# A change to a kernel

A Trainium2 kernel in raw Bass. Each change is traced through the code before it is run; then its result is given, and at the end why.

## The inputs

From the reference program:

~~~python
kernel_name = 'mk_flamingo_gated_d4_seqx_r8_c6f1cf'
~~~

The reference program's inputs, by name, type and shape:

~~~text
x: float32 [4, 256, 128]
ctx_1024: float32 [4, 256, 128]
mask_BxSxS2_bk0: bool [4, 256, 256]
g_xattn: float32 [4]
g_ffn: float32 [4]
L0_xattn_Wq: float32 [128, 128]
L0_xattn_Wk: float32 [128, 128]
L0_xattn_Wv: float32 [128, 128]
L0_xattn_Wo: float32 [128, 128]
L0_ffn_W_Q: float32 [128, 128]
L0_ffn_W_K: float32 [128, 128]
L0_ffn_W_O: float32 [128, 128]
L0_ffn_W_inv: float32 [128, 128]
L0_ffn_V_fwd: float32 [8, 128, 64]
L0_ffn_W_fwd: float32 [8, 128, 64]
L0_ffn_U_fwd: float32 [8, 128, 64]
L0_ffn_b_fwd: float32 [8, 128]
L0_ffn_V_inv: float32 [8, 128, 64]
L0_ffn_W_inv_exp: float32 [8, 128, 64]
L0_ffn_U_inv: float32 [8, 128, 64]
L0_ffn_b_inv: float32 [8, 128]
L0_ffn_router_w1: float32 [128, 128]
L0_ffn_router_b1: float32 [128]
L0_ffn_router_w2: float32 [8, 128]
L0_ffn_router_b2: float32 [8]
L0_ffn_alpha_bi: float32 []
L0_ffn_expert_bias: float32 [8]
L1_xattn_Wq: float32 [1024, 128]
L1_xattn_Wkv: float32 [2048, 128]
L1_xattn_Wo: float32 [128, 1024]
L1_xattn_nbias: float32 [1]
L1_ffn_centroids: float32 [8, 128]
L1_ffn_gamma: float32 [8, 128]
L1_ffn_beta: float32 [8, 128]
L1_ffn_W1: float32 [8, 512, 128]
L1_ffn_b1: float32 [8, 512]
L1_ffn_W2: float32 [8, 128, 512]
L1_ffn_b2: float32 [8, 128]
L2_ffn_kernel: float32 [128, 128]
L2_ffn_bias: float32 [128]
L2_ffn_a: float32 [128, 16]
L2_ffn_b: float32 [16, 128]
L3_xattn_ln_l_w: float32 [128]
L3_xattn_ln_l_b: float32 [128]
L3_xattn_ln_c_w: float32 [128]
L3_xattn_ln_c_b: float32 [128]
L3_xattn_Wq: float32 [128, 1024]
L3_xattn_Wkv: float32 [128, 2048]
L3_xattn_Wo: float32 [1024, 128]
L3_xattn_bo: float32 [128]
L3_ffn_gate_w: float32 [8, 128]
L3_ffn_gate_k: float32 [8, 128, 512]
L3_ffn_up_k: float32 [8, 128, 512]
L3_ffn_down_k: float32 [8, 512, 128]
L3_ffn_sh_gate: float32 [128, 256]
L3_ffn_sh_up: float32 [128, 256]
L3_ffn_sh_down: float32 [256, 128]
~~~

## The kernel

This version passes the check below. Parts that the changes do not touch are left out, as marked.

~~~python
from contextlib import ExitStack
import numpy as np
import concourse.bass as bass
from concourse import mybir
F32 = mybir.dt.float32
F32R = mybir.dt.float32r
U8 = mybir.dt.uint8
ALU = mybir.AluOpType
ACT = mybir.ActivationFunctionType
AX = mybir.AxisListType
P = 128
B, S, D = 4, 256, 128
T = B * S
NT = T // P
H = 16
HALF = 512
E = 8
BLK = 32
GH = P // BLK
NG = H // GH
DH8 = D // H
DH = 64
NQ = 4
# ... lines 24 to 43 left out
W_A = 2 * P
W_F0 = 4 * P
W_B = 4 * QW
W_F1 = 1024
W_F3 = 1536
W_SH = 768
NF = 4
class Order:
    def __init__(self, eng, sem):
        self.eng, self.sem = eng, sem
# ... lines 54 to 67 left out
    def wait(self):
        self.eng.wait_ge(self.sem, self.base if self.i is None else self.i * self.per + (self.base + self.local))
    def step(self, ins):
        self.done(ins)
        self.wait()
START = 4
class Signal:
    def __init__(self, sem, per, passes):
        self.sem, self.per, self.passes = sem, per, passes
    def at(self, call, i, k):
        return i * self.per + (call * self.per * self.passes + k + START)
def build(nc, x, ctx_tok, ctx_t, mask, small, wa0, wf0, wb1, wf1, wa2, wb3, wf3, out):
    stack = ExitStack()
    with stack:
        def sb(name, shape, dt=F32):
            return stack.enter_context(nc.sbuf_tensor(name, shape, dt))
        def sem(name):
            return stack.enter_context(nc.semaphore(name))
        sm = sb("small_operands", [P, N_SMALL])
        res = sb("residual", [P, NT, D])
        xn = sb("normed_tokens", [P, NT, D])
# ... lines 89 to 93 left out
        ch = sb("context_t_high", [P, T], F32R)
        cl = sb("context_t_low", [P, T], F32R)
# ... lines 96 to 107 left out
        raw_a = sb("raw_a", [P, E * W_F1])
        raw_b = sb("raw_b", [P, E * W_F3 + W_SH])
        RA0, RF0 = 0, NG * W_A
        RB3 = 0
        RB1, RA2, CAP = 0, NQ * W_B, NQ * W_B + NG * W_A
        cap = raw_b[:, CAP:CAP + B * 2 * S].rearrange("p (b k q) -> p b k q", b=B, k=2)
        NWF, NWR = 8192, 9472
        wf = sb("work", [P, NWF])
        wr = sb("work_split", [P, NWR], F32R)
        def col(name, a=0, n=None):
            at, width = SMALL[name]
            return sm[:, at + a:at + (width if n is None else a + n)]
        ident = col("ident")
        ps = stack.enter_context(nc.psum_tensor("banks", [P, 8, HALF], F32))
        def bank(i, n=1):
# ... lines 123 to 129 left out
        ld = {n: sem("loaded_" + n) for n in ("x", "x1", "ctx_t", "ctx_tok", "small", "rest", "mask", "a0", "f0", "b1", "f1", "a2", "b3", "f3")}
# ... lines 131 to 134 left out
        s_ctx = sem("context_split")
        s_ve = sem("ln_variance_ready")
        s_pow = sem("ln_power_ready")
        s_xn = sem("ln_tile_ready")
        s_xt = sem("ln_half_transposed")
        s_xf = sem("ln_half_copied")
        s_xs = sem("ln_half_split")
# ... lines 142 to 148 left out
        def signals(prefix, passes, **per):
            return {k: Signal(sem(f"{prefix}_{k}"), n, passes) for k, n in per.items()}
        def splits(m):
            return m - (m > 6)
        def norm_sums(dve, order, n, h, src):
# ... lines 154 to 164 left out
            nc.vector.tensor_scalar(z.ve[:, at], z.mv[:, at, 1], EPS, None, ALU.add).then_inc(s_ve, 1)
        def norm_tiles(dve, order, n, h, src, dst):
            z = Z[n == 5]
            at = slice(4 * h, 4 * h + 4)
            dve.wait_ge(s_ve, 2 * n + h + 1)
            dve.wait_ge(s_pow, 2 * n + h + 1)
            order.step(nc.vector.tensor_tensor(rt[:, :], z.rs[:, at], z.rs[:, at], ALU.mult))
            order.step(nc.vector.scalar_tensor_tensor(out=rt[:, :], in0=rt[:, :], scalar=-0.5, in1=z.ve[:, at],
                                                      op0=ALU.mult, op1=ALU.mult))
            order.step(nc.vector.scalar_tensor_tensor(out=z.rs[:, at], in0=rt[:, :], scalar=1.5, in1=z.rs[:, at],
                                                      op0=ALU.add, op1=ALU.mult))
# ... lines 176 to 197 stand in the diff
                    last = nc.tensor.transpose(ps[:, k + h, (t % 4) * P:(t % 4 + 1) * P], src[:, t, :], ident)
                last.then_inc(s_xt, 1)
        def norm_act(act, m, f32=True, high=None, w=None, b=None, k=6):
            for h in range(2):
                act.wait_ge(s_xt, 2 * m + h + 1)
                act.wait_ge(s_xs, 2 * splits(m))
                if f32 and w is None:
# ... lines 205 to 210 left out
        def norm_dve_split(dve, order, m, hi, lo, from_bank=True, k=6):
            for h in range(2):
                dve.wait_ge(s_xf, 2 * m + h + 1)
                src = bank(k + h) if from_bank else half(xf, h)
                if not from_bank:
                    order.step(nc.vector.tensor_copy(half(hi, h), src))
                nc.vector.tensor_tensor(half(lo, h), src, half(hi, h).bitcast(F32), ALU.subtract).then_inc(s_xs, 1)
# ... lines 218 to 231 left out
        def back_half(dve, order, r, n, h, signal=None):
            dve.wait_ge(s_rt, 2 * r + h + 1)
            t = res[:, 4 * h:4 * h + 4, :].rearrange("p t d -> p (t d)")
            ins = nc.vector.scalar_tensor_tensor(out=t, in0=bank(6 + h), scalar=gate[:, n:n + 1], in1=t,
                                                 op0=ALU.mult, op1=ALU.add)
            if signal is None:
                order.step(ins)
            else:
                ins.then_inc(signal, 1)
        A = signals("a", NG, w=2, q=4, hi=4, y=4, km=8, v=2, mx=16, red=16, m2=2, mt=2, yf=2, s=8, p=8, pv=8,
                    raw=2, rt=2, att=2)
# ... lines 243 to 265 left out
        def small_pe(pe, c, m):
            def at(i, name, k):
                pe.wait_ge(A[name].sem, A[name].at(c, i, k))
            def project(i, x, k):
# ... lines 270 to 273 left out
                src = (half(ch, h), half(cl, h)) if k else (half(xh, h), half(xl, h))
                mm3(bank(5), (a_wh[:, k * P:(k + 1) * P], a_wl[:, k * P:(k + 1) * P]), src).then_inc(A["q"].sem, 1)
# ... lines 276 to 356 left out
        def small_act(act, c):
            if c == 0:
                act.wait_ge(s_va, 1)
            else:
                act.wait_ge(ld["ctx_tok"], 16)
# ... lines 362 to 365 left out
            def high(i, x, k, used=True):
# ... lines 367 to 369 left out
                nc.scalar.activation(half(a_hi, k), bank(5), ACT.Copy).then_inc(A["hi"].sem, 1)
            def value_tiles(i, x):
                t = slice(4 * (x % 2), 4 * (x % 2) + 4)
                nc.scalar.activation(a_vg[:, t, :, 0:DH8],
                                     vsrc[:, t, bass.ds((i + x // 2) * BLK, BLK)].rearrange("p t (j d) -> p t j d", j=GH),
                                     ACT.Copy).then_inc(A["v"].sem, 1)
            def slot(i, x, asking, projecting, maxing):
# ... lines 377 to 385 left out
                nc.scalar.activation(half(a_raw, x % 2), bank(4), ACT.Copy).then_inc(A["raw"].sem, 1)
# ... lines 387 to 403 left out
        def small_weights(dve, c, i, raw, r0, loaded=None):
# ... lines 405 to 410 left out
        def small_dve(dve, order, c, raw, r0, before_last=None):
            def at(i, name, k):
                dve.wait_ge(A[name].sem, A[name].at(c, i, k))
            def stack(i, x, k):
                at(i, "hi", 2 * x + k + 1)
                nc.vector.scalar_tensor_tensor(out=half((a_y, a_ky)[k], x % 2), in0=half(a_hi, k).bitcast(F32),
                                               scalar=col(("lo_q", "lo_k")[k]), in1=bank(5),
                                               op0=ALU.mult, op1=ALU.add).then_inc(A["y"].sem, 1)
            def masked_keys(i, x, heads=range(GH)):
                at(i, "y", 2 * x + 2)
                for j in heads:
                    nc.vector.tensor_scalar(half(a_km[j], x % 2), half(a_ky, x % 2).bitcast(F32), col("one_rows"),
                                            col("head", j, 1), ALU.add, ALU.mult).then_inc(A["km"].sem, 1)
# ... lines 424 to 501 left out
        def small_out_act(act):
            for h in range(2):
                act.wait_ge(s_ot, h + 1)
                nc.scalar.activation(half(a_att_t, h), bank(h), ACT.Copy).then_inc(s_oc, 1)
        class Count:
            def __init__(self, name, total):
                self.sem, self.total = sem("w_" + name), total
            def wait(self, eng, c, n):
                if n > 0:
                    eng.wait_ge(self.sem, c * self.total + n)
        NG8 = 8 * NQ
        LAST = NQ - 1
        W = {n: Count(n, t) for n, t in dict(
            w=2 * NQ, qk=NG8, eh=NG8, el=NG8, vp=4 * NQ, va=4 * NQ, s=NG8, y=NG8, p=NG8, ps=NG8, pv=NG8, pvc=4 * NQ,
# ... lines 516 to 522 stand in the diff
        w_side = [t[:, a:a + 4096] for t, a in ((raw_b, 8192), (raw_a, 4096))]
        w_rb = [s[:, 0:2048] for s in w_side]
        w_rows = nc.dram_tensor("reciprocal_rows", (2 * 8, S), F32, kind="Internal").ap()
        w_pv = [[[t[:, a + 512 * k:a + 512 * (k + 1)] for k in range(4)] for t, a in ((wf, 6144), (s, 2048))]
# ... lines 527 to 538 left out
        def wide_pe(pe, c, m, raw, r0):
            def at(name, n):
                W[name].wait(pe, c, n)
            def project(x):
# ... lines 543 to 545 left out
                for n in range(2):
                    w = [t[:, n * QW + p * P:n * QW + (p + 1) * P] for t in w_w[i % 2]]
                    src = (half(ch, h), half(cl, h)) if n else (half(xh, h), half(xl, h))
                    mm3(bank(6 + n), w, src).then_inc(W["qk"].sem, 1)
# ... lines 550 to 607 left out
            def body(i):
                ahead = i < LAST
                for g in range(8):
                    x = 4 * i + g // 2
                    values(8 * i + g)
                    if g < 6 or ahead:
                        scores(8 * i + g + 2)
                    if g == 0:
                        at("va", 4 * i + 4)
                    if g % 2 == 0 and (g < 4 or ahead):
                        if g == 6:
                            at("va", 4 * i + 6)
                        project(x + 2)
                    if g % 2 == 1:
                        denominators(x)
                    if g == 5 and ahead:
                        at("el", 2 * (x + 2) + 2)
# ... lines 625 to 630 stand in the diff
                        output(i - 1, 0)
                    if g == 6 and not ahead:
                        output(i - 1, 1)
                if ahead:
                    if i:
                        output(i - 1, 1)
                    else:
                        at("el", 2 * (4 * i + 5) + 2)
                    for h in range(2):
                        at("acc", 2 * (i - 1) + h + 1)
# ... lines 641 to 655 stand in the diff
            def at(name, n):
                W[name].wait(act, c, n)
            def high(x):
# ... lines 659 to 661 left out
                nc.scalar.activation(half(w_q[0], h), bank(6), ACT.Copy).then_inc(W["eh"].sem, 1)
                at("qk", 2 * x + 2)
                nc.scalar.activation(half(w_k[0], h), bank(7), ACT.Copy).then_inc(W["eh"].sem, 1)
            def sums(x):
                at("pv", 2 * x + 2)
                at("o", 2 * (x // 4 - 2) + x % 2 + 1)
                nc.scalar.activation(w_pv[c][x // 4 % 2][x % 4], bank(4), ACT.Copy).then_inc(W["pvc"].sem, 1)
            def value_tiles(n, k):
# ... lines 670 to 673 left out
                nc.scalar.activation(w_v[:, 2 * m:2 * m + 2, :].rearrange("p t c -> p (t c)"),
                                     bank(k), ACT.Copy).then_inc(W["va"].sem, 1)
# ... lines 676 to 679 left out
            def body(i):
                ahead = i < LAST
                for g in range(8):
                    x = 4 * i + g // 2
                    if g % 2:
                        sums(x)
                    elif g < 4 or ahead:
                        high(x + 2)
                    if g < 6 or ahead:
                        weights(8 * i + g + 2)
                    if ahead and g == 5:
                        value_tiles(4 * i + 4, 6)
                        value_tiles(4 * i + 5, 7)
                if ahead:
                    value_tiles(4 * i + 6, 6)
                    value_tiles(4 * i + 7, 7)
# ... lines 696 to 703 left out
        def wide_pool(pool, c):
            def add(g):
# ... lines 706 to 708 left out
                nc.gpsimd.tensor_tensor(w_ps[g % 2].rearrange("p (h q) -> p h q", h=2), v[:, :, 0, :],
                                        v[:, :, 1, :], ALU.add).then_inc(W["ps"].sem, 1)
# ... lines 711 to 731 left out
        def wide_weights(dve, c, i, raw, r0, loaded=None):
            if loaded is not None:
                dve.wait_ge(loaded, 16)
            wide_weights_high(dve, c, i, raw, r0)
            wide_weights_low(dve, c, i, raw, r0)
        def wide_weights_high(dve, c, i, raw, r0):
            qkv = raw[:, i * W_B + r0:i * W_B + r0 + 3 * QW]
            W["qk"].wait(dve, c, 8 * (i - 1))
            nc.vector.tensor_copy(w_w[i % 2][0], qkv).then_inc(W["w"].sem, 1)
        def wide_weights_low(dve, c, i, raw, r0):
# ... lines 742 to 748 stand in the diff
                h = x % 2
# ... lines 750 to 783 left out
            def add(i, h):
                at("o", 2 * i + h + 1)
                at("acc", 2 * i + h)
                r = xn[:, 4 * h:4 * h + 4, :].rearrange("p t d -> p (t d)")
                nc.vector.tensor_tensor(r, r, bank(6 + h), ALU.add).then_inc(W["acc"].sem, 1)
            def body(i):
                ahead = i < LAST
                for g in range(8):
# ... lines 792 to 797 stand in the diff
                        wide_weights_high(dve, c, i + 1, raw, r0)
                    if g == 3 and ahead:
                        wide_weights_low(dve, c, i + 1, raw, r0)
                    if ahead:
                        if g == 7:
                            reciprocal(i)
                            if i:
                                add(i - 1, 0)
                                add(i - 1, 1)
                    else:
                        if g % 2 == 0 and g:
                            normalise(g // 2 - 1)
                        if g == 4:
# ... lines 811 to 816 stand in the diff
                    add(i, 0)
                    normalise(3)
                    between()
# ... lines 820 to 825 stand in the diff
                body(i)
        def tokens_in(dve, order, n, src, halves=(0, 1)):
            for h in halves:
                r = res[:, 4 * h:4 * h + 4, :].rearrange("p t d -> p (t d)")
                s = src[:, 4 * h:4 * h + 4, :].rearrange("p t d -> p (t d)")
                order.done(nc.vector.scalar_tensor_tensor(out=r, in0=s, scalar=gate[:, n:n + 1], in1=r,
                                                          op0=ALU.mult, op1=ALU.add))
# ... lines 833 to 842 left out
        def split_stack(order, w, at, last=False):
# ... lines 844 to 859 left out
        stk = stk_t[:, :, :]
        s_lg, s_lx, s_le, s_st, s_sk, s_wt = [sem(n) for n in (
# ... lines 862 to 869 left out
        def softmax_act(act, n, scale=1.0, src=lg, dst=ex):
            act.wait_ge(s_lx, n + 1)
            nc.scalar.activation(dst, src, ACT.Exp, scale=scale).then_inc(s_le, 1)
        def logits_pe(src, w, k, at=0, ready=None):
            for t in range(NT):
                if ready is not None and t % 4 == 0:
# ... lines 876 to 889 stand in the diff
        f_c = (wr[:, 4096:5120], wr[:, 5120:6144])
        f_wt = wr[:, 6144:7168]
        f_vw = [(wr[:, 640 * b:640 * b + 256], wr[:, 640 * b + 256:640 * b + 512]) for b in range(4)]
        f_sel = [wr[:, 640 * b + 512:640 * b + 640] for b in range(4)]
        f_cum = wf[:, 0:1024]
        f_xs = [wf[:, 1024 + 512 * k:1536 + 512 * k] for k in range(2)]
        f_z = [wf[:, 2048 + 512 * k:2560 + 512 * k] for k in range(2)]
# ... lines 897 to 905 left out
        def f0_compose_pe(pe):
            for k, n in enumerate(("W_Q", "W_K")):
                nc.tensor.matmul(ps[:, 5, k * P:(k + 1) * P], col("W_inv"), col(n), start=True, stop=True)
            nc.tensor.matmul(ps[:, 5, 2 * P:3 * P], col("W_Q"), col("router_w1"), start=True, stop=True).then_inc(s_fm, 1)
            pe.wait_ge(ld["f0"], 16)
# ... lines 911 to 914 left out
            nc.tensor.matmul(ps[:, 5, 0:P], f_inv[0], col("router_w1"), start=True, stop=True).then_inc(s_fm, 1)
# ... lines 916 to 918 left out
        def f0_compose_act(act):
            act.wait_ge(s_fm, 1)
            nc.scalar.activation(wf[:, 6464:6848], ps[:, 5, 0:3 * P], ACT.Copy).then_inc(s_fd, 1)
            for k in range(2):
                act.wait_ge(s_fm, 2 + k)
                nc.scalar.activation(f_raw[:, :, 0, k * P:(k + 1) * P], bank(k).rearrange("p (k c) -> p k c", k=NKT),
                                     ACT.Copy).then_inc(s_fd, 1)
            act.wait_ge(s_fm, 4)
            nc.scalar.activation(f_r[1], ps[:, 5, 0:P], ACT.Copy).then_inc(s_fd, 1)
            for k in range(2):
                act.wait_ge(s_fm, 5 + k)
                nc.scalar.activation(f_raw[:, :, 1, k * P:(k + 1) * P], bank(2 + k).rearrange("p (k c) -> p k c", k=NKT),
                                     ACT.Copy).then_inc(s_fd, 1)
        def f0_pe(pe, m):
# ... lines 933 to 963 left out
            def body(i, ahead):
                for n in range(4):
                    out(i, n)
                    if n < 2 or ahead:
                        products(i, n + 2)
                        routed(i, n + 2)
# ... lines 970 to 974 left out
            pe.wait_ge(s_wt, 1)
# ... lines 976 to 982 left out
        def f0_act(act):
            for br in range(2):
                act.wait_ge(s_fp, br + 1)
                nc.scalar.activation(f_h[br], bank(2 * br, 2), ACT.Gelu, bias=col("rb1")).then_inc(s_fh, 1)
            softmax_act(act, 0, src=lg2, dst=ex2)
            stack_act(act, 0, f_wt)
            for i in range(NKT):
                for n in range(4):
# ... lines 991 to 993 left out
                    nc.scalar.activation(f_xs[n % 2], bank(n % 2), ACT.Copy).then_inc(F["xs"].sem, 1)
            act.wait_ge(s_fb, 1)
            nc.scalar.activation(half(out_t, 0), bank(6), ACT.Copy).then_inc(s_fo, 1)
# ... lines 997 to 1006 left out
        def f0_dve(dve, order):
# ... lines 1008 to 1032 left out
            def body(i, ahead):
                for n in range(4):
                    if n < 2 or ahead:
                        weigh(i, n + 2)
                    if n < 2 and ahead:
                        weights(i + 1, n)
# ... lines 1039 to 1051 left out
            order.step(nc.vector.tensor_tensor(rcol2, rcol2, col("inv_n"), ALU.mult))
            order.step(nc.vector.tensor_tensor(ex2, ex2, across(rcol2), ALU.mult))
            hi, lo = [stk.rearrange("p t (b x e) -> p x b t e", b=2, x=2)[:, x] for x in range(2)]
            both = ex2.rearrange("p (b t) e -> p b t e", b=2)
            order.step(nc.vector.tensor_copy(hi.bitcast(F32R), both))
            nc.vector.tensor_tensor(lo.bitcast(F32R), both, hi, ALU.subtract).then_inc(s_st, 1)
# ... lines 1058 to 1067 stand in the diff
        g_sel = [wr[:, 9216 + 128 * k:9344 + 128 * k] for k in range(2)]
# ... lines 1069 to 1086 stand in the diff
        def f1_pe(pe, m):
            logits_pe(xf, col("centroids"), 5, ready=2 * m + 1)
            def up(i, n):
                s, h, f = n // 8, n // 4 % 2, n % 4
                if n % 8 == 0:
                    pe.wait_ge(G["w"].sem, G["w"].at(0, i, 5 * s + 5))
# ... lines 1093 to 1099 stand in the diff
                    s, h, f = n // 8, n // 4 % 2, n % 4
                    at("al", n + 1)
                    if f == 0:
                        at("t", 2 * s + h - 1)
                    last = mm3(bank(3 + h), [v[:, 512 + f * P:512 + (f + 1) * P] for v in g_w[s]], g_a[n % 4],
                               start=f == 0, stop=f == NF - 1)
                    last.then_inc(G["dn"].sem, 1)
# ... lines 1107 to 1115 stand in the diff
                    down(n)
# ... lines 1117 to 1130 stand in the diff
                    s, f = n // 8, n % 4
# ... lines 1132 to 1137 stand in the diff
                    if n % 8 == 4:
# ... lines 1139 to 1145 stand in the diff
                    h = n % 2
                    pool.wait_ge(G["t"].sem, G["t"].at(0, i, n + 1))
                    pool.wait_ge(G["acc"].sem, G["acc"].at(0, i, n - 1))
                    nc.gpsimd.tensor_tensor(half(out_t, h), half(out_t, h), g_t[h], ALU.add).then_inc(G["acc"].sem, 1)
            passes(pool, body)
        def f1_piece(dve, i, s, k):
            def expert(base, n):
                return sm[:, bass.ds(i * (2 * n) + (s * n + SMALL[base][0]), n)]
            w1 = raw_a[:, bass.ds(i * (2 * W_F1) + s * W_F1, 512)]
            w2 = raw_a[:, bass.ds(i * (2 * W_F1) + (s * W_F1 + 512), 512)]
            (hi, lo), gam = g_w[s], expert("gamma", 1)
            if k == 0:
                ins = nc.vector.tensor_scalar(hi[:, 0:512], w1, gam, None, ALU.mult)
            elif k == 1:
                ins = nc.vector.tensor_copy(hi[:, 512:1024], w2)
            elif k == 2:
                dve.wait_ge(G["w"].sem, G["w"].at(0, i, 5 * s + 1))
                ins = nc.vector.scalar_tensor_tensor(out=lo[:, 0:512], in0=w1, scalar=gam,
                                                     in1=hi[:, 0:512].bitcast(F32), op0=ALU.mult, op1=ALU.subtract)
            elif k == 3:
# ... lines 1166 to 1182 stand in the diff
            pick_max(order, oh, lg, t1, mcol)
            nc.vector.tensor_copy(lg, mcol.unsqueeze(2).to_broadcast((P, NT, E))).then_inc(s_lx, 1)
            dve.wait_ge(s_le, 2)
            order.step(nc.vector.tensor_scalar(ex, ex, 1.0, None, ALU.add))
# ... lines 1187 to 1190 left out
            def step(i, n, last_pass=False):
                def at(name, k):
                    dve.wait_ge(G[name].sem, G[name].at(0, i, k))
                s = n // 8
                at("a", n + 1)
                at("dn", n - 3)
                nc.vector.tensor_tensor(g_a[n % 4][1], g_af[n % 4], g_a[n % 4][0].bitcast(F32), ALU.subtract)\
                    .then_inc(G["al"].sem, 1)
                if n % 4 == 1 and n > 1:
                    weigh(dve, i, (n - 5) // 4)
                for k in () if s == 1 and last_pass or n >= 16 else {2: (0, 1), 3: (2,), 4: (3, 4)}.get(n % 8, ()):
                    if k == 0:
                        at("dn", 8 * s)
                        at("cb", s)
                    if s == 0:
                        f1_piece(dve, i, 1, k)
                    else:
                        f1_piece(dve, i + 1, 0, k)
            def body(i, last_pass):
                for n in range(2, 16 if last_pass else 18):
                    step(i, n, last_pass)
                if last_pass:
                    weigh(dve, i, 3)
            def weigh(dve, i, q):
# ... lines 1215 to 1219 left out
                nc.vector.scalar_tensor_tensor(out=g_t[h], in0=bank(3 + h), scalar=b2, in1=half(g_cw, h),
                                               op0=ALU.add, op1=ALU.mult).then_inc(G["t"].sem, 1)
# ... lines 1222 to 1227 left out
        def quant_pool(pool):
            pool.wait_ge(s_qm, 1)
            nc.gpsimd.partition_all_reduce(q_s[1][:, :], q_s[0][:, :], P, bass.bass_isa.ReduceOp.max).then_inc(s_qa, 1)
        def quant_pe(pe):
            nc.tensor.matmul(ps[:, 4, 0:D], col("lora_a"), col("lora_b"), start=True, stop=True).then_inc(s_ql, 1)
        def quant_dve_max(dve):
            nc.vector.tensor_reduce(q_s[0][:, :], col("quant_w"), AX.X, ALU.max, apply_absolute_value=True).then_inc(s_qm, 1)
        def quant_dve(dve, order):
# ... lines 1236 to 1244 left out
            nc.vector.tensor_tensor(w, w, ps[:, 4, 0:D], ALU.add).then_inc(s_qw, 1)
# ... lines 1246 to 1249 left out
        k_wt = wr[:, 8192:9216]
# ... lines 1251 to 1257 left out
        def f3_pe(pe, m):
            logits_pe(xf, col("gate_w"), 5, ready=2 * m + 1)
            pe.wait_ge(s_xs, 2 * splits(m) + 2)
            def up(i, n, shared=False):
                s, h, f, nf = (SHARED if shared else FULL)[n % 16]
                if h == 0 and f == 0:
                    if shared:
# ... lines 1265 to 1267 left out
                pe.wait_ge(K["a"].sem, K["a"].at(0, i, n - 1))
                for k in range(2):
# ... lines 1270 to 1276 stand in the diff
                def down(n):
                    s, h, f, nf = steps[n]
                    at("al", n + 1)
                    if f == 0:
                        at("t", 2 * s + h - 1)
                    c0 = (2 * nf + f) * P
                    mm3(bank(4 + h), [v[:, c0:c0 + P] for v in k_w[s]], k_a[n % 2], start=f == 0, stop=f == nf - 1)\
                        .then_inc(K["dn"].sem, 1)
# ... lines 1285 to 1309 stand in the diff
                at(i, "gu", n + 1)
                at(i, "a", n - 1)
                nc.scalar.activation(k_sg[n % 2], bank(n % 2), ACT.Silu).then_inc(K["sg"].sem, 1)
            def high(i, n):
# ... lines 1314 to 1323 stand in the diff
                        at(i, "t", 2 * s)
                        nc.scalar.activation(k_cw, bank(6, 2), ACT.Copy).then_inc(K["cc"].sem, 1)
# ... lines 1326 to 1332 stand in the diff
                    h = n % 2
                    pool.wait_ge(K["t"].sem, K["t"].at(0, i, n + 1))
                    pool.wait_ge(K["acc"].sem, K["acc"].at(0, i, n - 1))
                    nc.gpsimd.tensor_tensor(half(out_t, h), half(out_t, h), k_t[h], ALU.add).then_inc(K["acc"].sem, 1)
            with pool.Fori(0, PASSES) as i:
                body(i, 4)
            body(PASSES, 2)
        def f3_piece(dve, i, s, k):
# ... lines 1341 to 1347 left out
                ins = nc.vector.tensor_tensor(lo[:, c], w[:, c], hi[:, c].bitcast(F32), ALU.subtract)
# ... lines 1349 to 1357 stand in the diff
            order.step(nc.vector.tensor_copy(lg, ps[:, 5, 0:NT * E].rearrange("p (t e) -> p t e", t=NT)))
            softmax_dve(dve, order, 2)
            pick_max(order, oh, ex, t1, mcol)
            order.step(nc.vector.scalar_tensor_tensor(out=lg.rearrange("p t e -> p (t e)"), in0=oh.rearrange("p t e -> p (t e)"),
                                                      scalar=-2.0, in1=ex.rearrange("p t e -> p (t e)"),
                                                      op0=ALU.mult, op1=ALU.add))
# ... lines 1364 to 1402 left out
            def step(i, n, last_pass=False):
                at(i, "sg", n + 1)
                at(i, "al", n - 1)
                at(i, "ah", n - 1)
                nc.vector.tensor_tensor(k_af[n % 2], k_sg[n % 2], bank(2 + n % 2), ALU.mult).then_inc(K["a"].sem, 1)
                if n >= 1:
                    low(i, n - 1)
                if n % 4 == 2 and n > 2:
                    weigh(i, (n - 6) // 4)
                if n == 19:
                    weigh(i, 4)
                if n < 16:
                    for k in {3: (0, 1), 4: (2,), 5: (3, 4)}.get(n % 8, ()):
                        next_weights(i, n // 8, k, last_pass)
            def body(i, last_pass):
                for n in range(3, 20 if last_pass else 19):
                    step(i, n, last_pass)
                if last_pass:
                    low(i, 19)
                    weigh(i, 5)
# ... lines 1423 to 1425 left out
        def split_ctx(dve, order):
            dve.wait_ge(ld["ctx_t"], 16)
            order.step(nc.vector.tensor_copy(ch[:, :], out_t[:, :]))
            nc.vector.tensor_tensor(cl[:, :], out_t[:, :], ch[:, :].bitcast(F32), ALU.subtract).then_inc(s_ctx, 1)
        def mask_cap(dve, order):
            dve.wait_ge(ld["mask"], 16)
# ... lines 1432 to 1436 left out
        def start(eng, *uses):
            for use, names in uses:
                for name in names.split():
                    eng.sem_inc(use[name].sem, START)
        @block.sync
        def _(sp):
            def load(dst, src, name):
                sp.dma_start(dst, src).then_inc(ld[name], 16)
# ... lines 1445 to 1459 left out
            sp.wait_ge(G["w"].sem, G["w"].at(0, PASSES, 0))
# ... lines 1461 to 1465 left out
            for h in range(2):
                sp.wait_ge(s_res, h + 1)
                sp.dma_start(out[:, 4 * h:4 * h + 4, :], res[:, 4 * h:4 * h + 4, :]).then_inc(s_out, 16)
            sp.wait_ge(s_out, 32)
        @block.gpsimd
        def _(pool):
# ... lines 1472 to 1495 left out
        def _(act):
            start(act, (A, "hi v p raw"), (F, "xs"), (G, "a cc"), (K, "sg ah cc"))
            act.wait_ge(ld["small"], 16)
            nc.scalar.activation(gate[:, :], col("gates"), ACT.Tanh).then_inc(s_gate, 1)
            norm_act(act, 0, f32=False, high=xh)
            act.wait_ge(s_vp, 1)
            nc.scalar.activation(a_vall, bank(0, 2), ACT.Copy).then_inc(s_va, 1)
            small_act(act, 0)
            act.wait_ge(ld["rest"], 16)
# ... lines 1505 to 1521 left out
        def _(dve):
# ... lines 1523 to 1525 left out
            norm_dve_tokens(dve, order, 0, res, xn, None, lambda h: dve.wait_ge(ld[("x", "x1")[h]], 16))
# ... lines 1527 to 1529 left out
            dve.wait_ge(ld["rest"], 16)
            quant_dve_max(dve)
            dve.wait_ge(s_gate, 1)
            small_dve(dve, order, 0, raw_a, RA0, lambda: (f0_scales(dve, order), mask_cap(dve, order)))
            quant_dve(dve, order)
# ... lines 1535 to 1542 stand in the diff
                W["acc"].wait(dve, c, 2 * LAST + h + 1)
                tokens_in(dve, order, n, xn, (h,))
# ... lines 1545 to 1554 stand in the diff
                            lambda h: back_half(dve, order, 2, 3, h))
            norm_dve_split(dve, order, 4, xh, xl)
            def context_and_first():
# ... lines 1558 to 1560 left out
                tokens_in(dve, order, 4, a_att, (0,))
                norm_sums(dve, order, 6, 0, res)
                for h in range(2):
                    norm_tiles(dve, order, 5, h, ctok, ctok)
            def last_att(h):
# ... lines 1566 to 1572 stand in the diff
                order.step(nc.vector.tensor_tensor(r, bank(6 + h).rearrange("p (t d) -> p t d", t=4),
                                                   col("quant_bias").unsqueeze(1).to_broadcast((P, 4, D)), ALU.add))
                tokens_in(dve, order, 5, xn, (h,))
# ... lines 1576 to 1582 stand in the diff
            for h in range(2):
# ... lines 1584 to 1591 stand in the diff
                back_half(dve, order, 4, 7, h, s_res)
        @block.tensor
        def _(pe):
            start(pe, (A, "q mx mt s pv rt"), (F, "x yw u"), (G, "up dn cb"), (K, "gu dn cb"))
            pe.wait_ge(ld["small"], 16)
            norm_pe(pe, 0, 0)
            pe.wait_ge(ld["ctx_t"], 16)
# ... lines 1599 to 1605 left out
            pe.wait_ge(ld["rest"], 16)
# ... lines 1607 to 1610 left out
            f0_pe(pe, 1)
# ... lines 1612 to 1618 stand in the diff
            small_pe(pe, 1, 4)
# ... lines 1620 to 1653 left out
def layout(v):
# ... lines 1655 to 1706 left out
    for br, (nv, nw, nu) in enumerate((("V_fwd", "W_fwd", "U_fwd"), ("W_inv_exp", "V_inv", "U_inv"))):
        for k in range(NKT):
# ... lines 1709 to 1712 left out
            expert = 2 * k + r[None, :] // 64
# ... lines 1714 to 1750 left out
~~~

## The check

Each version is built for the chip and then run in the instruction-level simulator with its race detector on. The run must end, and the outputs must be finite and agree with the reference within bounds. A version can fail by a data race, a semaphore race, a deadlock, NaN or inf, wrong values, a read of memory that it has not written, or a refusal by the build. The simulator fills memory that was never written with NaN and refuses most reads of bytes that still belong to an earlier tile. The race detector takes semaphore waits and drains, with what follows from them, as order. Queue order serves between TensorE's matmuls and transposes, except in the row-tile case below; on another engine it does not order a compute instruction's write after an earlier compute instruction's read, whatever the distance. It also counts as data races, when nothing orders them, two engines on one PSUM bank and 32-partition quadrant, reads included; two matmuls from different row tiles of one tiling mode into one bank and quadrant; and two Pool instructions in which different Q7 cores both read or both write the same 16 partitions, the cores being counted from each operand's start partition. A wait on an engine's compute instruction covers its earlier compute instructions. Most reads of SBUF or PSUM bytes last written under another tensor's name are refused, padding included.

## Change 1, to the kernel above

~~~diff
--- before.py
+++ after.py
@@ -176,22 +176,32 @@
             for t in range(4 * h, 4 * h + 4):
                 nc.vector.tensor_scalar(dst[:, t, :], src[:, t, :], z.mv[:, t, 0:1], z.rs[:, t:t + 1],
                                         ALU.subtract, ALU.mult).then_inc(s_xn, 1)
-        def norm_dve_tokens(dve, order, n, src, dst, meanwhile=None, tail=None, first=0):
+        def norm_dve_tokens(dve, order, n, src, dst, meanwhile=None, tail=None, first=0, early=None):
             for h in range(first, 2):
                 if tail is not None:
                     tail(h)
                 norm_sums(dve, order, n, h, src)
+            if early is not None:
+                early()
+            for h in range(2):
+                norm_tiles(dve, order, n, h, src, dst)
             if meanwhile is not None:
                 meanwhile()
-            for h in range(2):
-                norm_tiles(dve, order, n, h, src, dst)
         def norm_pool(pool, n):
             z = Z[n == 5]
             for h in range(2):
                 at = slice(4 * h, 4 * h + 4)
                 pool.wait_ge(s_ve, 2 * n + h + 1)
                 nc.gpsimd.tensor_tensor(z.rs[:, at], z.ve[:, at], mhalf[:, :], ALU.pow).then_inc(s_pow, 1)
+        def stream(n, k=1):
+            for _ in range(n):
+                nc.tensor.matmul(ps[:, k, 0:P], ident, ident, start=True, stop=True)
         def norm_pe(pe, n, m, src=xn, k=6):
+            if n in (3, 4, 9):
+                stream(6)
+                for h in range(2):
+                    pe.wait_ge(s_ve, 2 * n + h + 1)
+                    stream(6)
             for h in range(2):
                 for t in range(4 * h, 4 * h + 4):
                     pe.wait_ge(s_xn, NT * n + t + 1)
@@ -516,7 +526,7 @@
             dn=4 * NQ, rec=LAST + 4, row=16 * LAST, rb=32 * LAST, sp=4, nm=4 * LAST, at=4, o=2 * NQ, acc=2 * NQ).items()}
         w_q = (wr[:, 0:1024], wr[:, 1024:2048])
         w_k = (wr[:, 2048:3072], wr[:, 3072:4096])
-        w_w = [(wr[:, a:a + 768], wr[:, a + 768:a + 1536]) for a in (6144, 4096)]
+        w_w = [(wr[:, a:a + 768], wr[:, a + 768:a + 1536]) for a in (7680, 4096)]
         w_v = wf[:, 0:2048].rearrange("p (t c) -> p t c", t=NT)
         w_p = [wf[:, 2048 + 1024 * k:3072 + 1024 * k] for k in range(3)]
         w_ps = [wf[:, 5120 + 512 * k:5632 + 512 * k] for k in range(2)]
@@ -625,6 +635,8 @@
                         wide_values(i + 1, 0, 6)
                         wide_values(i + 1, 1, 7)
                     if not ahead and g in (2, 4, 6):
+                        if c == 0 and g == 6:
+                            f1_shifts_pe(pe, range(4, 6), 0)
                         spread(g // 2 - 1)
                     if g == (7 if ahead else 4) and i:
                         at("el", 2 * (x + 2 if ahead else x + 1) + 2)
@@ -641,15 +653,21 @@
                         wide_values(i + 1, 2 + h, 6 + h)
                 else:
                     output(i, 0)
+                    if c == 0:
+                        f1_shifts_pe(pe, range(6, 8), 0)
                     spread(3)
                     output(i, 1)
             for h in range(2):
                 pe.wait_ge(s_xs, 2 * splits(m) + h + 1)
                 project(h)
+                if c == 0:
+                    f1_shifts_pe(pe, range(2 * h, 2 * h + 2), 4)
             at("va", 2)
             scores(0)
             at("va", 4)
             scores(1)
+            if c == 0:
+                pe.wait_ge(s_gd, 1)
             for i in range(NQ):
                 body(i)
         def wide_act(act, c, func, bias):
@@ -742,7 +760,7 @@
             qkv = raw[:, i * W_B + r0:i * W_B + r0 + 3 * QW]
             W["w"].wait(dve, c, 2 * i + 1)
             nc.vector.tensor_tensor(w_w[i % 2][1], qkv, w_w[i % 2][0].bitcast(F32), ALU.subtract).then_inc(W["w"].sem, 1)
-        def wide_dve(dve, order, c, raw, r0, between):
+        def wide_dve(dve, order, c, raw, r0, between, spare):
             def at(name, n):
                 W[name].wait(dve, c, n)
             def low(x):
@@ -792,6 +810,8 @@
                     x = 4 * i + g // 2
                     if g < 6 or ahead:
                         bound(8 * i + g + 2)
+                    if g == 5 and not ahead:
+                        spare(0)
                     if g % 2 == 0 and (g < 4 or ahead):
                         low(x + 2)
                     if g == 1 and ahead:
@@ -811,6 +831,7 @@
                             add(i - 1, 0)
                         if g == 6:
                             add(i - 1, 1)
+                            spare(1)
                         if g % 2 == 1:
                             reciprocal(LAST + g // 2)
                 if not ahead:
@@ -820,6 +841,8 @@
                     add(i, 1)
             low(0)
             low(1)
+            if c == 0:
+                f1_shifts_dve(dve, 0)
             bound(0)
             bound(1)
             for i in range(NQ):
@@ -876,14 +899,14 @@
                     nc.tensor.wait_ge(s_xf, ready + t // 4)
                 last = nc.tensor.matmul(ps[:, k, (at + t) * E:(at + t + 1) * E], src[:, t * P:(t + 1) * P], w, start=True, stop=True)
             last.then_inc(s_lg, 1)
-        def stack_pe(pe, n):
+        def stack_pe(pe, n, k=6):
             pe.wait_ge(s_st, n + 1)
             for t in range(NT):
-                last = nc.tensor.transpose(ps[0:BLK, 6 + t // 4, (t % 4) * P:(t % 4 + 1) * P], stk[:, t, :], ident)
+                last = nc.tensor.transpose(ps[0:BLK, k + t // 4, (t % 4) * P:(t % 4 + 1) * P], stk[:, t, :], ident)
             last.then_inc(s_sk, 1)
-        def stack_act(act, n, wt):
+        def stack_act(act, n, wt, k=6):
             act.wait_ge(s_sk, n + 1)
-            nc.scalar.activation(wt[0:BLK, :], ps[0:BLK, 6:8, :].rearrange("p a b -> p (a b)"), ACT.Copy).then_inc(s_wt, 1)
+            nc.scalar.activation(wt[0:BLK, :], ps[0:BLK, k:k + 2, :].rearrange("p a b -> p (a b)"), ACT.Copy).then_inc(s_wt, 1)
         F = signals("f0", NKT, w=6, x=4, yw=4, xs=4, z=4, u=4)
         s_fm, s_fd, s_fp, s_fh, s_fc, s_fb, s_fo, s_fq = [sem("f0_" + n) for n in (
             "weights_product", "weights_copied", "router_product", "router_hidden", "sums_split", "bias", "first_half", "second_half")]
@@ -1058,10 +1081,11 @@
             weigh(0, 0)
             weigh(0, 1)
             f0_passes(dve, body)
+            wide_weights(dve, 0, 0, raw_b, RB1, ld["b1"])
             dve.wait_ge(s_fb, 2)
             nc.vector.tensor_copy(half(out_t, 1), bank(7)).then_inc(s_fq, 1)
         G = signals("f1", E // 2, w=10, up=16, a=16, al=16, dn=16, cb=2, cc=2, t=4, acc=4)
-        s_gb = sem("f1_bias_product")
+        s_gb, s_gd = sem("f1_bias_product"), sem("f1_bias_shifted")
         g_w = [(wr[:, 2048 * s:2048 * s + 1024], wr[:, 2048 * s + 1024:2048 * s + 2048]) for s in range(2)]
         g_a = [(wr[:, 4096 + 1024 * k:4608 + 1024 * k], wr[:, 4608 + 1024 * k:5120 + 1024 * k]) for k in range(4)]
         g_wt = wr[:, 8192:9216]
@@ -1069,18 +1093,19 @@
         g_af = [wf[:, 4096 + 512 * k:4608 + 512 * k] for k in range(4)]
         g_cw = wf[:, 1024:2048]
         g_t = [wf[:, 2048 + 512 * k:2560 + 512 * k] for k in range(2)]
-        g_shift = wf[:, 3072:3072 + E * NF]
         g_b1 = [wf[:, 3104 + NF * k:3104 + NF * (k + 1)] for k in range(2)]
         PASSES = E // 2
-        def passes(eng, body):
-            with eng.Fori(0, PASSES - 1) as i:
+        def passes(eng, body, stacked=None):
+            if stacked is not None:
+                body(0, False, stacked)
+            with eng.Fori(0 if stacked is None else 1, PASSES - 1) as i:
                 body(i, False)
             body(PASSES - 1, True)
-        def f1_shifts_pe(pe):
+        def f1_shifts_pe(pe, experts, k):
             pe.wait_ge(ld["f1"], 16)
-            for e in range(E):
+            for e in experts:
                 for f in range(NF):
-                    last = nc.tensor.matmul(ps[:, 4, e * NF + f:e * NF + f + 1],
+                    last = nc.tensor.matmul(ps[:, k, e * NF + f:e * NF + f + 1],
                                             raw_a[:, e * W_F1 + f * P:e * W_F1 + (f + 1) * P], col("beta", e, 1),
                                             start=True, stop=True)
             last.then_inc(s_gb, 1)
@@ -1093,7 +1118,7 @@
                 pe.wait_ge(G["a"].sem, G["a"].at(0, i, max(0, n - 2)))
                 mm3(ps[:, (0, 1, 2, 7)[n % 4], :], [v[:, f * P:(f + 1) * P] for v in g_w[s % 2]],
                     (half(xh, h), half(xl, h))).then_inc(G["up"].sem, 1)
-            def body(i, last_pass):
+            def body(i, last_pass, stacked=None):
                 def at(name, k):
                     pe.wait_ge(G[name].sem, G[name].at(0, i, k))
                 def down(n):
@@ -1107,9 +1132,12 @@
                 for n in range(16):
                     if n + 2 < 16 or not last_pass:
                         up(i, n + 2)
+                    if n == 0 and stacked is not None:
+                        stacked()
                     if n % 8 == 2:
                         s = n // 8
                         at("cc", s)
+                        pe.wait_ge(s_wt, 2)
                         for h in range(2):
                             last = nc.tensor.matmul(bank(5 + h), g_sel[s], half(g_wt, h), start=True, stop=True)
                         last.then_inc(G["cb"].sem, 1)
@@ -1117,14 +1145,11 @@
             pe.wait_ge(s_xs, 2 * splits(m) + 2)
             up(0, 0)
             up(0, 1)
-            stack_pe(pe, 1)
-            pe.wait_ge(s_wt, 2)
-            passes(pe, body)
+            passes(pe, body, lambda: stack_pe(pe, 1, 5))
             back_pe(pe, G["acc"], 0)
         def f1_act(act):
             softmax_act(act, 1, scale=-1.0)
-            stack_act(act, 1, g_wt)
-            def body(i, last_pass):
+            def body(i, last_pass, stacked=None):
                 def at(name, k):
                     act.wait_ge(G[name].sem, G[name].at(0, i, k))
                 for n in range(16):
@@ -1132,6 +1157,8 @@
                     at("up", n + 1)
                     at("al", n - 3)
                     at("dn", n - 3)
+                    if n == 2 and stacked is not None:
+                        stacked()
                     b, hidden = g_b1[s][:, f:f + 1], bank((0, 1, 2, 7)[n % 4])
                     nc.scalar.activation(g_af[n % 4], hidden, ACT.Relu, bias=b).then_inc(s_act, 1)
                     nc.scalar.activation(g_a[n % 4][0], hidden, ACT.Relu, bias=b).then_inc(G["a"].sem, 1)
@@ -1139,7 +1166,7 @@
                         at("cb", s + 1)
                         at("t", 2 * s)
                         nc.scalar.activation(g_cw, bank(5, 2), ACT.Copy).then_inc(G["cc"].sem, 1)
-            passes(act, body)
+            passes(act, body, lambda: stack_act(act, 1, g_wt, 5))
         def f1_pool(pool):
             def body(i, last_pass):
                 for n in range(4):
@@ -1166,17 +1193,18 @@
                 dve.wait_ge(G["w"].sem, G["w"].at(0, i, 5 * s + 2))
                 ins = nc.vector.tensor_tensor(lo[:, 512:1024], w2, hi[:, 512:1024].bitcast(F32), ALU.subtract)
             else:
-                nc.vector.tensor_tensor(g_b1[s], g_shift[:, bass.ds(i * (2 * NF) + s * NF, NF)], expert("b1", NF), ALU.add)
+                nc.vector.tensor_copy(g_b1[s], expert("b1", NF))
                 ins = nc.vector.tensor_copy(g_sel[s], expert("sel_e", P))
             ins.then_inc(G["w"].sem, 1)
-        def f1_first(dve):
+        def f1_first(dve, part):
             dve.wait_ge(ld["f1"], 16)
-            for k in range(4):
+            for k in (range(2), range(2, 4))[part]:
                 f1_piece(dve, 0, 0, k)
-        def f1_shifts_dve(dve, order):
-            dve.wait_ge(s_gb, 1)
-            order.step(nc.vector.tensor_copy(g_shift, ps[:, 4, 0:E * NF]))
-            f1_piece(dve, 0, 0, 4)
+        def f1_shifts_dve(dve, part):
+            dve.wait_ge(s_gb, 2 * part + 2)
+            n = E * NF // 2
+            b1 = col("b1", part * n, n)
+            nc.vector.tensor_tensor(b1, b1, ps[:, (4, 0)[part], part * n:(part + 1) * n], ALU.add).then_inc(s_gd, 1)
         def f1_dve(dve, order):
             dve.wait_ge(s_lg, 3)
             order.step(nc.vector.tensor_copy(lg, ps[:, 5, 0:NT * E].rearrange("p (t e) -> p t e", t=NT)))
@@ -1270,7 +1298,7 @@
                     c0 = (k * nf + f) * P
                     last = mm3(bank(2 * k + n % 2), [v[:, c0:c0 + P] for v in k_w[s]], (half(xh, h), half(xl, h)))
                 last.then_inc(K["gu"].sem, 1)
-            def body(i, last_pass, shared):
+            def body(i, last_pass, shared, stacked=False):
                 steps = SHARED if shared else FULL
                 def at(name, k):
                     pe.wait_ge(K[name].sem, K[name].at(0, i, k))
@@ -1285,25 +1313,26 @@
                 for n in range(len(steps)):
                     if n + 2 < len(steps) or not shared:
                         up(i, n + 2, shared or (last_pass and n + 2 >= 16))
+                    if n == 0 and stacked:
+                        stack_pe(pe, 2)
                     if n % 8 == 3 and not shared:
                         s = n // 8
                         at("cc", s)
+                        pe.wait_ge(s_wt, 3)
                         for h in range(2):
                             last = nc.tensor.matmul(bank(6 + h), k_sel[s], half(k_wt, h), start=True, stop=True)
                         last.then_inc(K["cb"].sem, 1)
                     down(n)
             up(0, 0)
             up(0, 1)
-            stack_pe(pe, 2)
-            pe.wait_ge(s_wt, 3)
-            with pe.Fori(0, PASSES - 1) as i:
+            body(0, False, False, True)
+            with pe.Fori(1, PASSES - 1) as i:
                 body(i, False, False)
             body(PASSES - 1, True, False)
             body(PASSES, True, True)
             back_pe(pe, K["acc"], 2)
         def f3_act(act):
             softmax_act(act, 2)
-            stack_act(act, 2, k_wt)
             def at(i, name, k):
                 act.wait_ge(K[name].sem, K[name].at(0, i, k))
             def gates(i, n):
@@ -1314,10 +1343,12 @@
                 at(i, "a", n + 1)
                 at(i, "dn", n - 1)
                 nc.scalar.activation(k_a[n % 2][0], k_af[n % 2], ACT.Copy).then_inc(K["ah"].sem, 1)
-            def body(i, last_pass):
+            def body(i, last_pass, stacked=None):
                 for n in range(1, 20 if last_pass else 17):
                     gates(i, n)
                     high(i, n - 1)
+                    if n == 1 and stacked is not None:
+                        stacked()
                     if n % 8 == 5:
                         s = n // 8
                         at(i, "cb", s + 1)
@@ -1326,7 +1357,7 @@
                 if last_pass:
                     high(i, 19)
             gates(0, 0)
-            passes(act, body)
+            passes(act, body, lambda: stack_act(act, 2, k_wt))
         def f3_pool(pool):
             def body(i, count):
                 for n in range(count):
@@ -1349,9 +1380,9 @@
             else:
                 ins = nc.vector.tensor_copy(k_sel[s], sm[:, bass.ds(i * (2 * P) + (s * P + SMALL["sel_e"][0]), P)])
             ins.then_inc(K["w"].sem, 1)
-        def f3_first(dve):
+        def f3_first(dve, part):
             dve.wait_ge(ld["f3"], 16)
-            for k in range(5):
+            for k in (range(2), range(2, 5))[part]:
                 f3_piece(dve, 0, 0, k)
         def f3_dve(dve, order):
             dve.wait_ge(s_lg, 4)
@@ -1535,8 +1566,7 @@
             norm_dve_tokens(dve, order, 1, res, xn, None, lambda h: back_half(dve, order, 0, 0, h))
             norm_dve_split(dve, order, 1, xh, xl)
             f0_dve(dve, order)
-            norm_dve_tokens(dve, order, 2, res, xn, lambda: wide_weights(dve, 0, 0, raw_b, RB1, ld["b1"]),
-                            lambda h: back_half(dve, order, 1, 1, h))
+            norm_dve_tokens(dve, order, 2, res, xn, None, lambda h: back_half(dve, order, 1, 1, h))
             norm_dve_split(dve, order, 2, xh, xl, k=4)
             order.step(nc.vector.memset(xn[:, :, :], 0.0))
             def wide_half(c, n, h):
@@ -1545,10 +1575,11 @@
             def wide_first(c, n, k):
                 wide_half(c, n, 0)
                 norm_sums(dve, order, k, 0, res)
-            wide_dve(dve, order, 0, raw_b, RB1, lambda: wide_first(0, 2, 3))
-            norm_dve_tokens(dve, order, 3, res, xn, lambda: f1_first(dve), lambda h: wide_half(0, 2, h), 1)
+            wide_dve(dve, order, 0, raw_b, RB1, lambda: (f1_shifts_dve(dve, 1), wide_first(0, 2, 3)), lambda k: f1_first(dve, k))
+            norm_dve_tokens(dve, order, 3, res, xn, None, lambda h: wide_half(0, 2, h), 1)
             norm_dve_split(dve, order, 3, xh, xl)
-            f1_shifts_dve(dve, order)
+            dve.wait_ge(s_gd, 2)
+            f1_piece(dve, 0, 0, 4)
             f1_dve(dve, order)
             tokens_in(dve, order, 3, xn)
             norm_dve_tokens(dve, order, 4, res, xn, lambda: small_weights(dve, 1, 0, raw_b, RA2, ld["a2"]),
@@ -1566,7 +1597,8 @@
                 dve.wait_ge(A["att"].sem, A["att"].at(1, NG, 0))
                 tokens_in(dve, order, 4, a_att, (h,))
             small_dve(dve, order, 1, raw_b, RA2, context_and_first)
-            norm_dve_tokens(dve, order, 6, res, xn, lambda: norm_dve_split(dve, order, 5, ch, cl, False), last_att, 1)
+            norm_dve_tokens(dve, order, 6, res, xn, lambda: wide_weights(dve, 1, 0, raw_a, RB3, ld["b3"]), last_att, 1,
+                            lambda: norm_dve_split(dve, order, 5, ch, cl, False))
             def quantised(h):
                 dve.wait_ge(s_rt, 2 * 3 + h + 1)
                 r = xn[:, 4 * h:4 * h + 4, :]
@@ -1576,7 +1608,6 @@
             for h in range(2):
                 quantised(h)
                 norm_sums(dve, order, 7, h, res)
-            wide_weights(dve, 1, 0, raw_a, RB3, ld["b3"])
             for h in range(2):
                 norm_tiles(dve, order, 7, h, res, xn)
                 norm_sums(dve, order, 8, h, xn)
@@ -1584,8 +1615,8 @@
                 norm_tiles(dve, order, 8, h, xn, xn)
             norm_dve_split(dve, order, 7, xh, xl, False)
             order.step(nc.vector.tensor_copy(xn[:, :, :], col("bo").unsqueeze(1).to_broadcast((P, NT, D))))
-            wide_dve(dve, order, 1, raw_a, RB3, lambda: wide_first(1, 6, 9))
-            norm_dve_tokens(dve, order, 9, res, xn, lambda: f3_first(dve), lambda h: wide_half(1, 6, h), 1)
+            wide_dve(dve, order, 1, raw_a, RB3, lambda: wide_first(1, 6, 9), lambda k: f3_first(dve, k))
+            norm_dve_tokens(dve, order, 9, res, xn, None, lambda h: wide_half(1, 6, h), 1)
             norm_dve_split(dve, order, 8, xh, xl)
             f3_dve(dve, order)
             for h in range(2):
@@ -1612,7 +1643,6 @@
             wide_first_values_pe(pe, 0)
             norm_pe(pe, 2, 2, k=4)
             wide_pe(pe, 0, 2, raw_b, RB1)
-            f1_shifts_pe(pe)
             norm_pe(pe, 3, 3)
             f1_pe(pe, 3)
             norm_pe(pe, 4, 4)
~~~

### Trace

1. Hunks in order.
 - `norm_dve_tokens`: `early` added; `meanwhile` moves after `norm_tiles`.
 - `stream`: dummy matmuls into bank 1, columns 0:128. `norm_pe` runs them for n = 3, 4, 9, with waits on `s_ve`.
 - `w_w[0]`: from `wr` 6144:7680 to 7680:9216.
 - `wide_pe`: `f1_shifts_pe` in four parts, two into bank 4 and two into bank 0; new wait on `s_gd`.
 - `wide_dve`: `spare(0)`, `spare(1)` and `f1_shifts_dve(dve, 0)`.
 - `stack_pe`, `stack_act`: bank parameter `k`.
 - `f0_dve`: `wide_weights` call 0 moved in, before the `s_fb` wait.
 - f1: `s_gd` is new, `g_shift` goes, shifts are added into `b1` in `sm`; `passes` peels trip 0, where the stack runs on banks 5 and 6.
 - f3: the same peeling with banks 6 and 7; `f3_first` in parts.
 - DVE main: `f1_piece(dve, 0, 0, 4)` after an `s_gd` wait; `wide_weights` call 1 earlier.

2. Do the dummy matmuls meet a reader of bank 1? For n = 4 they follow f1, where n % 4 == 1 uses bank 1, last at n = 13. `down(13)` waits for `al` 14, and the DVE gives that after `at("a", 14)`; the ACT increments `a` after both Relus of that bank. `back_half` reads banks 6 and 7. For n = 3 and 9 the last score tiles are 30 and 31, consumed before `values(30)` and `values(31)` can run, on the natural reading of the omitted helper lines. The `s_ve` waits are 7/8, 9/10 and 19/20; each norm adds two, and `norm_sums` of those norms needs no transpose from `norm_pe` first. No cycle.

3. `norm_dve_tokens` order. For n = 4, `small_weights` now follows the tiles, and PE waits for those tiles before it needs the weights. For n = 6 the split of norm 5 is passed as `early`, so it keeps its place between sums and tiles. `wide_weights(dve, 1, ...)` then precedes `quantised`. Its target is `wr` 7680:9216; `last_att` comes after small call 1, so the small attention buffers are finished. `raw_a` is guarded by `ld["b3"]`. The quant operands' addresses are left out.

4. `w_w[0]` written at the end of f0 while PE may still run f0. Printed f0 users of `wr`: `f_vw` and `f_sel` up to 2560, `f_c` 4096:6144, `f_wt` 6144:7168. The old base 6144 would have hit `f_wt`; 7680 does not. `w_w[1]` is 4096:5632, `w_q` and `w_k` are 0:4096. The `qk` wait has n = -8 and vanishes, harmless for the first write. Lines 527-538 and 897-905 are left out, so other users cannot be checked.

5. Shifts, part 0. After `project(0)`, experts 0 and 1 write bank 4, columns 0:8. Norm 2 used `k=4`, so bank 4 held its half 0. PE has waited for `s_xs` of half 0, whose DVE subtraction reads bank 4 after the ACT copy signalled `s_xf`. While the DVE splits half 1 it reads bank 5. Experts 2 and 3 write 8:16, and `s_gb` reaches 2. DVE waits `2 * 0 + 2` = 2, adds 16 columns into `b1` and sets `s_gd` to 1. PE waits for 1 before `body(0)`, so `pv`, which ACT's `sums` reads in bank 4, starts later. The DVE issues this after `low(0)` and `low(1)`, which need only both projections: no cycle with PE.

6. Shifts, part 1, trip i = 3. At g = 6 PE has issued `values(30)` before the shift matmuls. If tile 30 sat in banks 0 and 1, its weights are complete by `values(30)`, which needs `w_p` of 30. Experts 4 and 5 write columns 16:24, then 6 and 7 write 24:32 after `output(3, 0)`. `s_gb` goes to 4; DVE in `between` waits for 4, reads `ps[:, 0, 16:32]` and sets `s_gd` to 2. Could `spread` overwrite bank 0? At g = 2 `spread(0)` runs while score tiles 27 and 28 are live, which argues for another bank; its lines are left out. `up(0, 0)` rewrites bank 0 only after `s_xs` of norm 3, later on the DVE queue.

7. `b1` indices: part p covers p*16 to p*16+16; `expert("b1", NF)` reads i*8 + s*4. Experts 0-7 map onto 0:32, the same layout. The same-engine read after write is closed by `dve.wait_ge(s_gd, 2)`, which also covers part 0. `ld["rest"]` was awaited long before. `g_shift` has no remaining printed reader.

8. `spare`. At i = 3, g = 5 DVE has done `bound(31)`, the last score tile; `spare(0)` writes `g_w[0]` high, `wr` 0:1024, the old `w_q[0]`. `bound(31)` can work only on finished scores, so no later score read of `w_q` remains. `spare(1)` writes 1024:2048, with waits for `G["w"]` START+1 and START+2 met by pieces 0 and 1. Piece 4 brings the count to START+5, what `up(0, 0)` wants. For call 1, `k_w` can reach into `w_k`, also dead by then. `raw_a` for f1 does not meet `w_side[0]` in `raw_b`; f3 in `raw_b` does not meet `w_side[1]` in `raw_a`.

9. f1 stack. PE n = 0: `up(0, 2)` with `a` 0, then `stack_pe` waits for `s_st` 2 and writes banks 5 and 6. Bank 5 logits were copied before the DVE could form `stk`; bank 6 was freed by `s_xs`. ACT handles n = 0 and 1, and at n = 2 needs `up` 3, issued before the stack, then copies. PE at n = 1 issues `up(0, 3)` into bank 7, outside 5 and 6; its wait `a` 1 is met at ACT n = 0. At n = 2 PE waits for `s_wt` 2 before `g_sel` uses `g_wt` and rewrites banks 5 and 6. In the old code `s_st` preceded every ACT step, so the DVE prelude cannot need f1's activations first. Trips are 0, then 1 and 2, then 3.

10. f3 stack. PE: `up(0, 2)` waits for `a` 1, which needs `gates(0, 0)`, issued first. Then banks 6 and 7 are written. ACT: `gates(0, 1)`, `high(0, 0)`, stack copy. `down(0)` needs `al` 1, which follows `ah` 1. At n = 3 PE waits for `s_wt` 3, and ACT waits for `cb` only at n = 5. Ups use banks 0-3, downs 4 and 5. No cycle.

11. No fault follows from printed lines. The riskiest new access is the bank 4 shift against norm 2's split, closed by the `s_xs` wait per half and by `pe.wait_ge(s_gd, 1)`. The residue is hidden layouts: `wr` 7680:9216 and bank 0 beside `spread`. The forecast is a pass.

Verdict before the run: it passes the check (chance of passing: 77 in 100).

### Result

The version passed the check. It also gave the right result on a Trainium2 chip.

## Why change 1 passed

A near version failed with a data race:

~~~text
PsumBankConflict: PSUM bank conflict (core 0): PE WRITE(banks) and the earlier Activation READ(banks) both use PSUM bank 6, partitions 0-31, and nothing orders them: the earlier instruction is Activation instruction #408 and engine PE is only synchronized with Activation instructions through #407.
Prior Instruction I-1525 : ACT Activation wait:S[ln_half_split]>=10 out=[dt.float32@normed_t_set:[[1024, 128], [1, 512]]] in=[dt.float32@banks_set+3072:[[4096, 128], [1, 512]], dt.float32@small_operands_set+917:[[3374, 128], [1, 1]], dt.float32@small_operands_set+916:[[3374, 128], [1, 1]], 0] func=ActivationFunctionType.Identity  update:S[ln_half_copied]++1
[cut]
~~~

From that version to this one:

~~~diff
--- before.py
+++ after.py
@@ -177,9 +177,11 @@
                 nc.vector.tensor_scalar(dst[:, t, :], src[:, t, :], z.mv[:, t, 0:1], z.rs[:, t:t + 1],
                                         ALU.subtract, ALU.mult).then_inc(s_xn, 1)
-        def norm_dve_tokens(dve, order, n, src, dst, meanwhile=None, tail=None, first=0):
+        def norm_dve_tokens(dve, order, n, src, dst, meanwhile=None, tail=None, first=0, early=None):
             for h in range(first, 2):
                 if tail is not None:
                     tail(h)
                 norm_sums(dve, order, n, h, src)
+            if early is not None:
+                early()
             for h in range(2):
                 norm_tiles(dve, order, n, h, src, dst)
@@ -1592,12 +1594,10 @@
                 for h in range(2):
                     norm_tiles(dve, order, 5, h, ctok, ctok)
-            def context_split():
-                norm_dve_split(dve, order, 5, ch, cl, False)
-                wide_weights(dve, 1, 0, raw_a, RB3, ld["b3"])
             def last_att(h):
                 dve.wait_ge(A["att"].sem, A["att"].at(1, NG, 0))
                 tokens_in(dve, order, 4, a_att, (h,))
             small_dve(dve, order, 1, raw_b, RA2, context_and_first)
-            norm_dve_tokens(dve, order, 6, res, xn, context_split, last_att, 1)
+            norm_dve_tokens(dve, order, 6, res, xn, lambda: wide_weights(dve, 1, 0, raw_a, RB3, ld["b3"]), last_att, 1,
+                            lambda: norm_dve_split(dve, order, 5, ch, cl, False))
             def quantised(h):
                 dve.wait_ge(s_rt, 2 * 3 + h + 1)
~~~

The easiest break is norm 6's transposes into bank 6 over norm 5's copy. Before each transpose `norm_pe` waits only on `s_xn`; it has no wait on `s_xf`. PE is therefore ordered after the ACT read only through the DVE.

In this version `early` runs `norm_dve_split(dve, order, 5, ch, cl, False)` before `norm_tiles` of norm 6. The split waits for `s_xf` 11 and 12, after ACT has read banks 6 and 7. The tiles increment `s_xn` later on the same queue. The check takes semaphore waits, with what follows from them, as order: the DVE had waited for both ACT reads before it issued these tiles, so PE, which waits for the tiles, inherits both reads.

The near version passed the split as `meanwhile`, which runs after the tiles. The message names an ACT read at `banks_set+3072`, which is 6 * 512, so bank 6. It waited for `ln_half_split` >= 10, which is 2 * `splits(5)`: norm 5, half 0. PE was synchronized only through #407, and the read is #408. The message does not print the PE instruction; it is likely norm 6's first transpose.

The deciding rule, two engines on one bank and quadrant with nothing ordering them, stands in the message and the check. The Trainium skill's PSUM page calls the collision a hardware error on trn2. The near version on a chip: not run.

The trace in hindsight. Step 3 touched the deciding place: "so it keeps its place between sums and tiles". It recorded the order but not what it protects: the `s_xf` waits 11 and 12 ahead of `s_xn`. Step 11 named bank 4 as the riskiest access instead, closed by a sound argument. 

Step 4 rested on left-out layouts for `wr` 7680:9216, step 6 on the `spread` lines, step 3 on the quant addresses, step 8 on `k_w`, and step 2 on a natural reading of helper lines. The simulator pass settles those doubts for the check. The correct result on the chip shows no harm there, without proving an order.

To carry over. When work is moved past `norm_tiles`, check whether a wait inside it, here on `s_xf`, was the only thing ordering PE's next write to a PSUM bank after ACT's read of it.
